# A change to a kernel

A Trainium2 kernel in raw Bass. Each change is traced through the code before it is run; then its result is given, and at the end why.

## The inputs

From the reference program:

~~~python
kernel_name = 'mk_lm_tower_d1_tok_ids768_r4_fb9ed2'
~~~

The reference program's inputs, by name, type and shape:

~~~text
x: int32 [32, 128]
mask_BS_i1_0: int32 [32, 128]
fside_BSS_graph: float32 [32, 128, 128]
L0_tok_tok_emb: float32 [30522, 192]
L0_tok_seg_emb: float32 [2, 192]
L0_tok_pos_emb: float32 [128, 192]
L0_tok_dense_w: float32 [192, 192]
L0_tok_dense_b: float32 [192]
L0_tok_ln_gamma: float32 [192]
L0_tok_ln_beta: float32 [192]
L0_attn_Wq: float32 [192, 768]
L0_attn_bq: float32 [768]
L0_attn_Wk: float32 [192, 768]
L0_attn_bk: float32 [768]
L0_attn_Wv: float32 [192, 768]
L0_attn_bv: float32 [768]
L0_attn_Wo: float32 [768, 192]
L0_attn_bo: float32 [192]
L0_ffn_Wr: float32 [8, 192]
L0_ffn_Wi: float32 [8, 768, 192]
L0_ffn_bi: float32 [8, 768]
L0_ffn_Wo: float32 [8, 192, 768]
L0_ffn_bo: float32 [8, 192]
~~~

## The kernel

This version passes the check below. Parts that the changes do not touch are left out, as marked.

~~~python
import concourse.bass as bass
from concourse import mybir
from contextlib import ExitStack
f32 = mybir.dt.float32
f32r = mybir.dt.float32r
bf16 = mybir.dt.bfloat16
i32 = mybir.dt.int32
u32 = mybir.dt.uint32
ALU = mybir.AluOpType
ACT = mybir.ActivationFunctionType
AX = mybir.AxisListType
P = 128
B, S, D = 32, 128, 192
DC = D // 2
NH, HD = 12, 64
A = NH * HD
HALF = 32
BAND = 2 * HALF + 1
G = 4
NG = B // G
SLOT = HALF + S
PITCH = NH * SLOT
HEAD_PAIRS = ((0, 4), (4, 6))
NE, F = 8, 768
FC = F // P
T = B * S
REGION = T + P
ROW = D + 2
NOWHERE = NE * REGION
TILES = (2 * T + NE * (P - 1)) // P
NO_TOKEN = 2 * T
CONSTANTS = 23
KC = 5
def wait_apart(eng, passed, sem, value):
    if not isinstance(value, int):
        value = eng.to_reg(value)
        eng.wait_ge(passed, 1)
    if not isinstance(value, int) or value > 0:
        eng.wait_ge(sem, value)
def exists(m):
    return not isinstance(m, int) or 0 <= m < B
def wait_count(eng, sem, value):
    if not isinstance(value, int) or value > 0:
        eng.wait_ge(sem, value)
def attention_block(nc, dram, route):
    x_ids, mask, graphT = dram["ids"], dram["mask"], dram["graphT"]
    out, shear, rows = dram["out"], dram["shear"], dram["rows"]
    ctx = ExitStack()
    with ctx:
        def sb(name, shape, dt=f32):
            return ctx.enter_context(nc.sbuf_tensor(name, shape, dt))
        def sem(name):
# ... lines 53 to 66 stand in the diff
        ident = sb("ident", [P, P])
        before = sb("before", [P, P], bf16)
        ones_bf = sb("ones_bf", [P, P], bf16)
        expert_i = sb("expert_i", [P, NE], i32)
        token_i = sb("token_i", [P, B], i32)
        expert_no = sb("expert_no", [P, NE])
        token_no = sb("token_no", [P, B])
        minus_half = sb("minus_half", [P, 1])
        ids = sb("ids", [P, B + G], i32)
        seg_i = sb("seg_i", [P, B + G], i32)
        seg_f = sb("seg_f", [P, B + G])
        ids4 = sb("ids4", [P, G], i32)
# ... lines 79 to 89 stand in the diff
        h_ve = sb("h_ve", [P, 1])
        h_rstd = sb("h_rstd", [P, 1])
        hn = sb("hn", [P, D])
# ... lines 93 to 100 left out
        h_res = sb("h_res", [P, B, D])
        xT = sb("xT", [P, 4, G * S], f32r)
        qT = sb("qT", [P, A // P, G * S])
        kT = sb("kT", [P, A // P, G * S])
        v = sb("v", [P, G, A])
        score = [sb(f"score{k}", [P, NH, S]) for k in range(2)]
        prob = [sb(f"prob{k}", [P, NH, S]) for k in range(2)]
# ... lines 108 to 114 left out
        probT = sb("probT", [P, NH, S])
        oT = sb("oT", [P, A // P, S])
# ... lines 117 to 140 left out
        ps_probT = [ctx.enter_context(nc.psum_tensor(f"ps_probT{i}", [P, 512], f32)) for i in range(2)]
        ps_o = ctx.enter_context(nc.psum_tensor("ps_o", [P, 1024], f32))
        ps_a = ctx.enter_context(nc.psum_tensor("ps_a", [P, 512], f32))
        ps_x = ctx.enter_context(nc.psum_tensor("ps_x", [P, 512], f32))
        ps_score = ps_s[:].rearrange("p (o i s) -> p o i s", o=2, s=S)
        ps_qk = [ps_s[:, 0:512], ps_s[:, 512:1024]]
        ps_oT = ps_o[:, 0:A].rearrange("p (c s) -> p c s", s=S)
        ps_attn = ps_o[:, A:A + D]
        ps_logits = ps_x[:, 0:NE]
        ps_rank = ps_x[:, 16:16 + NE]
        ps_total = ps_x[:, 32:32 + NE]
        ps_agg = ps_a[0:DC, 0:2 * S].rearrange("p (c s) -> p c s", s=S)
# ... lines 153 to 158 stand in the diff
        pad_zero = sem("pad_zero")
        setup_pool = sem("setup_pool")
        setup_dve = sem("setup_dve")
        w_hi = sem("w_hi")
        w_lo = sem("w_lo")
# ... lines 164 to 169 stand in the diff
        proj_mm = sem("proj_mm")
        h0_done = sem("h0_done")
        h0_rstd = sem("h0_rstd")
        hn_done = sem("hn_done")
        h1_done = sem("h1_done")
# ... lines 175 to 205 left out
        x2T_ev = sem("x2T_ev")
        logit_mm = sem("logit_mm")
        choice = sem("choice")
# ... lines 209 to 214 left out
        rowa_free = [sem(f"rowa_free{k}") for k in range(2)]
        rowb_free = [sem(f"rowb_free{k}") for k in range(2)]
        block = ctx.enter_context(nc.Block())
        def bcast(row):
            return bass.AP(row.tensor, row.offset, [[0, P]] + list(row.ap))
        def all_heads(stat, w=BAND):
            return stat[:].unsqueeze(2).broadcast_to([P, NH, w])
        @block.sync
# ... lines 223 to 237 stand in the diff
            sp.dma_start(w_router[:], dram["router"].rearrange("(c p) e -> p c e", p=DC)).then_inc(const_in, 16)
            sp.dma_start(w_o[:], dram["wo"].rearrange("(c p) e -> p c e", p=P)).then_inc(const_in, 16)
            sp.wait_ge(setup_pool, 1)
# ... lines 241 to 245 left out
            def store_h2(m, k):
                wait_apart(sp, setup_pool, h2_done, 3 * m + 1)
                sp.dma_start(out[bass.ds(m * S, S), :], h2[k % 2][:]).then_inc(out_free[k % 2], 16)
            def shift(c, k):
                wait_apart(sp, setup_pool, score_ev, 2 * c + 2)
                sp.dma_start(shear[0:P * PITCH].rearrange("(n h m) -> n h m", h=NH, m=SLOT)[:, :, HALF:SLOT],
                             score[k % 2][:]).then_inc(shear_out, 16)
                wait_apart(sp, setup_pool, shear_out, 16 * c + 16)
                wait_apart(sp, setup_pool, probT_mm, 3 * c - 3)
                sp.dma_start(prob[k % 2][:, :, 0:BAND],
                             bass.AP(shear.tensor, 0, [[PITCH + 1, P], [SLOT, NH], [1, BAND]])).then_inc(band_in, 16)
            def group(g):
                n = 4 * g
                if exists(n + 4):
                    for k in range(G):
                        wait_apart(sp, setup_pool, agg_mm, n + k + 1)
                        load_graph(n + 4 + k, k)
                for k in range(G):
# ... lines 264 to 266 left out
                    if exists(c - 1):
                        wait_apart(sp, setup_pool, band_in, 16 * c)
# ... lines 269 to 278 left out
        def _(pool):
            setup = [0]
            def made(ins):
                setup[0] += 1
                ins.then_inc(setup_pool, 1)
                pool.wait_ge(setup_pool, setup[0])
            made(pool.memset(prob[0][:], 0.0))
            made(pool.memset(ids[:, B:B + G], 0))
            pool.wait_ge(ids_in, 32)
            pool.tensor_copy(ids4[:], ids[:, 0:G]).then_inc(staged, 1)
            pool.wait_ge(staged, 1)
            def gather(k):
                pool.indirect_dma_start(tok[k][:], None, dram["tok_emb"],
# ... lines 292 to 294 left out
            made(pool.memset(seg_i[:, B:B + G], 0))
            made(pool.tensor_copy(seg_f[:], seg_i[:]))
            pool.tensor_copy(seg4[:], seg_f[:, 0:G]).then_inc(staged, 1)
            made(pool.memset(minus_half[:], -0.5))
            made(pool.memset(ident[:], 0.0))
            made(pool.affine_select(out=ident[:], in_=ident[:], compare_op=ALU.not_equal, fill=1.0, base=0,
# ... lines 301 to 307 left out
            made(pool.iota(token_i[:], pattern=[[S, B]], base=0, channel_multiplier=1))
            made(pool.tensor_copy(token_no[:], token_i[:]))
            made(pool.tensor_scalar(route[:], expert_no[:], float(REGION), None, ALU.mult))
            made(pool.memset(ones_bf[:], 1.0))
# ... lines 312 to 334 stand in the diff
                wait_apart(pool, setup_pool, done, 2 * n + 1)
                pool.tensor_tensor(out_[:], ve[:], minus_half[:], ALU.pow).then_inc(done, 1)
            def rstd0(a):
                rstd(h0_done, 3 * a + 3, h_mv, h_ve, h_rstd, 1e-12, h0_rstd, a)
            def affine(a, k):
                wait_apart(pool, setup_pool, hn_done, a + 1)
                pool.tensor_tensor(hg[:], hn[:], gamma[:], ALU.mult).then_inc(h1_done, 1)
                wait_apart(pool, setup_pool, h1_done, 2 * a + 1)
                pool.tensor_tensor(h1[k % 2][:], hg[:], beta[:], ALU.add).then_inc(h1_done, 1)
            def keep(a, k):
                wait_apart(pool, setup_pool, h1_done, 2 * a + 2)
                pool.tensor_tensor(h_res[:, bass.ds(a, 1), :].rearrange("p o d -> p (o d)"), h1[k % 2][:],
                                   attn_bo[:], ALU.add).then_inc(kept, 1)
            def rstd1_(a):
                rstd(h1_stat, 2 * a + 2, mv1, ve1, rstd1, 1e-5, h1_rstd, a)
            def low_part(a, k):
                wait_apart(pool, setup_pool, x_done, 3 * a + 3)
# ... lines 352 to 357 stand in the diff
                pool.tensor_copy(ids4[:], ids[:, bass.ds(4 * g + 8, G)]).then_inc(staged, 1)
                wait_apart(pool, setup_pool, staged, 2 * g + 5)
            def subtract_max(n, k):
                wait_apart(pool, setup_pool, max_done, 2 * n + 2)
# ... lines 362 to 365 left out
            def scatter(n, k):
                wait_apart(pool, setup_pool, placed, 9 * n + 9)
                pool.tensor_copy(row_a[k % 2][:, D + 1:D + 2], token_no[:, bass.ds(n, 1)]).then_inc(row_done, 1)
                wait_apart(pool, setup_pool, rowb_x, n + 1)
                pool.tensor_copy(row_b[k % 2][:, D + 1:D + 2], token_no[:, bass.ds(n, 1)]).then_inc(row_done, 1)
                wait_apart(pool, setup_pool, row_done, 2 * n + 2)
# ... lines 372 to 386 stand in the diff
                gather(k)
            def group(g):
                n = 4 * g
# ... lines 390 to 393 left out
                for k in range(G):
# ... lines 395 to 397 left out
                    if more and k == 0:
                        embed(a, 0)
                    if more and k:
                        low_part(a + (0, 0, 1, 3)[k], (0, 0, 1, 3)[k])
                    if more and k == 2:
                        affine(a + 2, 2)
                    if exists(c - 4):
                        scatter(c - 4, k)
                    if more and k < 2:
                        embed(a + k + 1, k + 1)
                        rstd0(a + k)
                        affine(a + k, k)
                    if more and k == 2:
                        rstd1_(a + 2)
                        rstd0(a + 3)
# ... lines 413 to 417 left out
                    if more and k == 1:
# ... lines 419 to 421 left out
                        embed(a + 3, 3)
                    if more and k == 2:
                        affine(a + 3, 3)
                        keep(a + 2, 2)
                        low_part(a + 2, 2)
                        rstd1_(a + 3)
                        keep(a + 3, 3)
# ... lines 429 to 439 left out
            for k in range(2):
                pool.wait_ge(rowa_free[k], 16 * (B // 2 + 1))
                pool.wait_ge(rowb_free[k], 16 * (B // 2 + 1))
        @block.scalar
        def _(act):
            for m, raw in (("q", qT), ("k", kT), ("v", v)):
                w, flat = dram["w" + m], raw[:].rearrange("p a b -> p (a b)")
                act.dma_start(flat[:, 0:A], w[0:P]).then_inc(w_in[m], 16)
                act.dma_start(flat[0:64, A:2 * A], w[P:D]).then_inc(w_in[m], 16)
                act.dma_start(flat[64:P, A:2 * A], w[0:64]).then_inc(w_in[m], 16)
# ... lines 450 to 460 stand in the diff
                               ACT.Copy).then_inc(xt_ev, 1)
            def high(m, raw):
                act.wait_ge(w_in[m], 16 * 6)
                act.activation(w_split[m][:, 0:3, :].rearrange("p c n -> p (c n)"),
                               raw[:].rearrange("p a b -> p (a b)")[:, 0:3 * A], ACT.Copy).then_inc(w_hi, 1)
                i = "qkv".index(m)
                for p in (64, 96):
                    act.activation(bias_hi[p:p + 1, i, :], bias_row[m][p:p + 1, :], ACT.Copy).then_inc(w_hi, 1)
            def qk(g, t):
                act.wait_ge(qk_mm[0], 6 * g + t + 1)
                j = 2 * t
                dst = (qT if j < 6 else kT)[:, j % 6, :]
                act.activation(dst, ps_qk[0], ACT.Copy).then_inc(qk_ev[0], 1)
            def v_low(n, k):
                act.wait_ge(v_mm[0], n + 1)
                act.activation(v[:, k, 0:A // 2], ps_v[0][:, 0:A // 2], ACT.Copy).then_inc(v_ev[0], 1)
            def scores(n, k, units=(0, 1)):
# ... lines 478 to 480 left out
                for u in units:
                    i0, i1 = HEAD_PAIRS[u]
                    act.wait_ge(score_mm, 2 * n + u + 1)
                    act.activation(by_bank[:, :, i0:i1, :], ps_score[:, :, 0:i1 - i0, :], ACT.Copy).then_inc(score_ev, 1)
            def exps(n, k):
# ... lines 486 to 488 left out
                act.activation(e_zero[:], band_max0[:], ACT.Exp, scale=-1.0).then_inc(exp_done, 1)
            def prob_t2(n, k):
                act.wait_ge(probT_mm, 3 * n + 3)
                act.activation(probT[:, 8:12, :], ps_probT[(3 * k + 2) % 2][:].rearrange("p (h s) -> p h s", s=S),
                               ACT.Copy).then_inc(probT2_ev, 1)
            def fill(n, k):
                act.wait_ge(norm_done, 5 * n + 4)
                act.activation(prob[k % 2][:, :, BAND:S], all_heads(p_zero, S - BAND), ACT.Copy).then_inc(fill_done, 1)
            def copy_row(n, k):
                act.wait_ge(x2_done, n + 1)
                act.wait_ge(rowb_free[k % 2], 8 * (n - k) + 16 * (k // 2) + 16)
                act.activation(row_b[k % 2][:, 0:D], row_a[k % 2][:, 0:D], ACT.Copy).then_inc(rowb_x, 1)
            def o_t(n, half):
                act.wait_ge(oT_mm, 2 * n + half + 1)
                c0, c1 = ((0, 4), (4, 6))[half]
                act.activation(oT[:, c0:c1, :], ps_oT[:, c0:c1, :], ACT.Copy).then_inc(oT_ev, 1)
            def x2_t(n):
                act.wait_ge(x2T_mm, n + 1)
                act.activation(x2T[:], ps_x2T, ACT.Copy).then_inc(x2T_ev, 1)
# ... lines 508 to 522 stand in the diff
                qk(0, t)
            def group(g):
                n = 4 * g
                a = n + 4
                more = exists(a)
# ... lines 528 to 538 stand in the diff
                        agg(a + (0, 1, 3)[k])
                    if exists(c - 2):
# ... lines 541 to 543 left out
                        x_t(a + 2, 2)
                    if exists(c - 2):
# ... lines 546 to 553 stand in the diff
                        qk(g + 1, 0)
                    if exists(c - 1):
# ... lines 556 to 568 stand in the diff
            group(NG - 1)
            group(NG)
        @block.vector
# ... lines 572 to 580 stand in the diff
                dve.bn_aggr(h_mv[:], h_stats[:]).then_inc(h0_done, 1)
            def norm0(a):
                dve.wait_ge(h0_rstd, 2 * a + 2)
                dve.tensor_scalar(hn[:], h0[:], h_mv[:, 0:1], h_rstd[:, 0:1], ALU.subtract, ALU.mult).then_inc(hn_done, 1)
            def stat1(a, k):
                dve.wait_ge(h1_done, 2 * a + 2)
                dve.bn_stats(stats1[:], h1[k % 2][:]).then_inc(h1_stat, 1)
                wait_apart(dve, setup_pool, h1_stat, 2 * a + 1)
                dve.bn_aggr(mv1[:], stats1[:]).then_inc(h1_stat, 1)
            def x_parts(a, k):
                dve.wait_ge(h1_rstd, 2 * a + 2)
                if k >= 2 or not isinstance(a, int):
                    dve.wait_ge(xt_mm, a - 1)
                cat = x_cat[k % 2][:].rearrange("p c s -> p (c s)")
                dve.tensor_scalar(cat[:, 0:D].bitcast(f32r), h1[k % 2][:], mv1[:, 0:1], rstd1[:, 0:1],
                                  ALU.subtract, ALU.mult).then_inc(x_done, 1)
                dve.tensor_scalar(cat[:, 2 * D:2 * D + 64].bitcast(f32r), h1[k % 2][:, P:D], mv1[:, 0:1], rstd1[:, 0:1],
                                  ALU.subtract, ALU.mult).then_inc(x_done, 1)
                dve.tensor_scalar(x_full[:], h1[k % 2][:], mv1[:, 0:1], rstd1[:, 0:1],
                                  ALU.subtract, ALU.mult).then_inc(x_done, 1)
            def low(m, raw):
                i = "qkv".index(m)
                flat = raw[:].rearrange("p a b -> p (a b)")
                dve.wait_ge(w_hi, 3 * i + 3)
                dve.tensor_tensor(w_split[m][:, 3, :], flat[:, 0:A], w_split[m][:, 0, :].bitcast(f32),
                                  ALU.subtract).then_inc(w_lo, 1)
                dve.tensor_tensor(w_split[m][0:64, 4, :], flat[0:64, A:2 * A], w_split[m][0:64, 1, :].bitcast(f32),
                                  ALU.subtract).then_inc(w_lo, 1)
                dve.memset(w_split[m][64:P, 4, :].bitcast(f32), 0.0).then_inc(w_lo, 1)
                dve.wait_ge(w_lo, 5 * i + 3)
                dve.tensor_copy(w_split[m][64:65, 4, :], bias_hi[64:65, i, :].bitcast(f32)).then_inc(w_lo, 1)
                dve.tensor_tensor(w_split[m][96:97, 4, :], bias_row[m][96:97, :], bias_hi[96:97, i, :].bitcast(f32),
                                  ALU.subtract).then_inc(w_lo, 1)
            def qk(g, t):
                dve.wait_ge(qk_mm[1], 6 * g + t + 1)
                j = 2 * t + 1
                dst = (qT if j < 6 else kT)[:, j % 6, :]
                dve.tensor_copy(dst, ps_qk[1]).then_inc(qk_ev[1], 1)
# ... lines 619 to 657 left out
            def choose(n):
                dve.wait_ge(logit_mm, n + 1)
                dve.tensor_copy(logits[:], ps_logits).then_inc(choice, 1)
                wait_apart(dve, setup_pool, choice, 8 * n + 1)
                dve.max(top[:], logits[:]).then_inc(choice, 1)
                wait_apart(dve, setup_pool, choice, 8 * n + 2)
                dve.max_index(top_i[:], top[:], logits[:]).then_inc(choice, 1)
                dve.wait_ge(choice, 8 * n + 3)
                dve.tensor_copy(top_f[:], top_i[:, 0:2]).then_inc(choice, 1)
                dve.wait_ge(choice, 8 * n + 4)
                dve.tensor_scalar(is_1[:], expert_no[:], top_f[:, 0:1], None, ALU.is_equal).then_inc(choice, 1)
                dve.tensor_scalar(is_2[:], expert_no[:], top_f[:, 1:2], None, ALU.is_equal).then_inc(choice, 1)
                dve.wait_ge(choice, 8 * n + 6)
                dve.tensor_tensor(is_any[:], is_1[:], is_2[:], ALU.add).then_inc(choice, 1)
                dve.tensor_tensor(gap[:], top[:, 1:2], top[:, 0:1], ALU.subtract).then_inc(choice, 1)
            def place(n, k):
                dve.wait_ge(rank_mm, n + 1)
                dve.wait_ge(rank_free, n + 1)
                dve.tensor_tensor(where[:], ps_rank, route[:], ALU.add).then_inc(placed, 1)
                dve.tensor_tensor(route[:], ps_total, route[:], ALU.add).then_inc(rank_free, 1)
                dve.wait_ge(placed, 9 * n + 1)
                dve.tensor_tensor(pick1[:], where[:], is_1[:], ALU.mult).then_inc(placed, 1)
                dve.tensor_tensor(pick2[:], where[:], is_2[:], ALU.mult).then_inc(placed, 1)
                dve.wait_ge(placed, 9 * n + 3)
                dve.tensor_reduce(pos_f[:, 0:1], pick1[:], AX.X, ALU.add).then_inc(placed, 1)
                dve.tensor_reduce(pos_f[:, 1:2], pick2[:], AX.X, ALU.add).then_inc(placed, 1)
                dve.wait_ge(placed, 9 * n + 5)
                dve.wait_ge(rowb_free[k % 2], 8 * (n - k) + 16 * (k // 2) + 16)
                dve.tensor_copy(pos[k % 2][:], pos_f[:]).then_inc(placed, 1)
                dve.wait_ge(e_gap_done, n + 1)
                dve.tensor_scalar(one_e[:], e_gap[:], 1.0, None, ALU.add).then_inc(placed, 1)
                dve.wait_ge(placed, 9 * n + 7)
                dve.reciprocal(row_a[k % 2][:, D:D + 1], one_e[:]).then_inc(placed, 1)
                dve.wait_ge(placed, 9 * n + 8)
                dve.tensor_tensor(row_b[k % 2][:, D:D + 1], row_a[k % 2][:, D:D + 1], e_gap[:], ALU.mult).then_inc(placed, 1)
# ... lines 693 to 706 stand in the diff
                n = 4 * g
                a = n + 4
                more = exists(a)
                for k in range(G):
                    c = n + k
# ... lines 712 to 730 stand in the diff
                        stat1(a + 2, 2)
# ... lines 732 to 747 stand in the diff
                        residual(a + 2, 2)
                    if more and k < 3:
                        stat1(a + first, first)
                    if more and k == 3:
                        for t in range(2, 6):
                            qk(g + 1, t)
# ... lines 754 to 756 left out
            group(NG - 1)
            group(NG)
# ... lines 759 to 784 stand in the diff
            TERMS = ((0, 0), (1, 1), (2, 2), (0, 3), (3, 4))
            def qk(g, j):
                bank, t = j % 2, j // 2
                if t == 0:
                    pe.wait_ge(xt_ev, 4 * g + 4)
                if t:
                    pe.wait_ge(qk_ev[bank], 6 * g + t)
                elif not isinstance(g, int) or g:
                    pe.wait_ge(score_ev, 8 * g)
                m = "q" if j < 6 else "k"
                for i, (cx, cw) in enumerate(TERMS):
                    mm = pe.matmul(ps_qk[bank], w_split[m][:, cw, (j % 6) * P:(j % 6 + 1) * P], xT[:, cx, :],
                                   start=i == 0, stop=i == KC - 1)
                mm.then_inc(qk_mm[bank], 1)
            def values(n, k, half):
                for i, (cx, cw) in enumerate(TERMS):
                    mm = pe.matmul(ps_v[half][:, 0:A // 2], xT[:, cx, k * S:(k + 1) * S],
                                   w_split["v"][:, cw, half * (A // 2):(half + 1) * (A // 2)],
                                   start=i == 0, stop=i == KC - 1)
                mm.then_inc(v_mm[half], 1)
            def values_low(n, k, mixed):
                pe.wait_ge(h0_done, 3 * mixed - 2)
                if exists(n - 4):
                    pe.wait_ge(x2T_ev, n - 3)
                values(n, k, 0)
            def values_high(n, k, turned):
                pe.wait_ge(xt_ev, turned)
# ... lines 812 to 814 left out
            def scores(g, k, u):
# ... lines 816 to 822 left out
                for i in range(i0, i1):
                    for o in range(2):
                        mm = pe.matmul(ps_score[:, o, i - i0, :], qT[64 * o:64 * o + 64, i, k * S:(k + 1) * S],
                                       kT[64 * o:64 * o + 64, i, k * S:(k + 1) * S], start=True, stop=True)
                mm.then_inc(score_mm, 1)
            def turn_prob(n, k, u):
# ... lines 829 to 836 left out
                for h in range(4 * u, 4 * u + 4):
                    mm = pe.transpose(ps_probT[i % 2][:, (h % 4) * S:(h % 4 + 1) * S], prob[k % 2][:, h, :], ident[:])
                mm.then_inc(probT_mm, 1)
            def weigh(n, k, u):
# ... lines 841 to 849 left out
                for h in range(4 * u, 4 * u + 4):
                    r = 64 * (h % 2)
                    mm = pe.matmul(ps_oT[r:r + 64, h // 2, :], v[:, k, h * HD:(h + 1) * HD], probT[:, h, :],
                                   start=True, stop=True)
                if u:
                    mm.then_inc(oT_mm, 1)
            def output(n):
                pe.wait_ge(oT_ev, 2 * n + 2)
                for c in range(A // P):
                    mm = pe.matmul(ps_attn, oT[:, c, :], w_o[:, c, :], start=c == 0, stop=c == A // P - 1)
                mm.then_inc(attn_mm, 1)
            def turn_x2(n, k, mixed):
                pe.wait_ge(x2_done, n + 1)
                pe.wait_ge(h0_done, 3 * mixed - 2)
                if exists(n + 3):
                    pe.wait_ge(v_ev[0], n + 4)
                for c in range(2):
                    mm = pe.transpose(ps_x2T[:, c, :], row_a[k % 2][:, c * DC:(c + 1) * DC], ident[:])
                mm.then_inc(x2T_mm, 1)
            def router(n, turned):
                pe.wait_ge(x2T_ev, n + 1)
                pe.wait_ge(xt_ev, turned)
                if exists(n + 3):
                    pe.wait_ge(v_ev[1], n + 4)
                pe.wait_ge(rank_free, n + 1)
                for c in range(2):
                    mm = pe.matmul(ps_logits, x2T[:, c, :], w_router[:, c, :], start=c == 0, stop=c == 1)
                mm.then_inc(logit_mm, 1)
            def rank(n):
# ... lines 879 to 892 stand in the diff
            pe.wait_ge(w_lo, 15)
            def group(g):
                n = 4 * g
                a = n + 4
                more = exists(a)
                for k in range(G):
# ... lines 899 to 907 stand in the diff
                    if exists(c):
                        scores(g, k, 0)
                    if exists(c - 4):
                        rank(c - 4)
                    if exists(c):
                        values_low(c, k, mixed[k])
                    if exists(c - 2):
# ... lines 915 to 951 stand in the diff
                group(g)
            group(NG - 1)
            group(NG)
def expert_block(nc, dram, route):
    out, rows = dram["out"], dram["rows"]
    ctx = ExitStack()
    with ctx:
        def sb(name, shape, dt=f32):
            return ctx.enter_context(nc.sbuf_tensor("ffn_" + name, shape, dt))
        def sem(name):
            return ctx.enter_context(nc.semaphore("ffn_" + name))
        w_in = sb("w_in", [DC + 1, NE, 2, F])
        w_out = sb("w_out", [P, NE, FC, D])
        out_b = sb("out_b", [P, NE, D])
        ident = sb("ident2", [P, P])
# ... lines 967 to 997 left out
        ps_xT = ctx.enter_context(nc.psum_tensor("ps_xT", [P, 512], f32))
        ps_h = [ctx.enter_context(nc.psum_tensor(f"ps_h{k}", [P, 1024], f32)) for k in range(2)]
        ps_hT = ctx.enter_context(nc.psum_tensor("ps_hT", [P, 1024], f32))
        ps_y = ctx.enter_context(nc.psum_tensor("ps_y", [P, 512], f32))
# ... lines 1002 to 1043 left out
        def _(pool):
# ... lines 1045 to 1061 left out
            def add(t, k):
# ... lines 1063 to 1160 left out
        def _(pe):
            pe.wait_ge(made_d, DVE_MADE)
            def turn_x(t, k, kx):
                pe.wait_ge(x_in[kx], 16 * (t // RING) + 16 if isinstance(t, int) else 4 * (t - kx) + 16)
                for c in range(2):
                    mm = pe.transpose(ps_xT[0:DC, (2 * k + c) * P:(2 * k + c + 1) * P], x[kx][:, c * DC:(c + 1) * DC], ident[:])
                mm.then_inc(xT_mm, 1)
            def up(t, k):
                e = pe.value_load(expert_of[0:1, bass.ds(t, 1)], min_val=0, max_val=NE - 1)
                pe.wait_ge(xT_ev, t + 1)
                for c0, c1 in ((0, 512), (512, F)):
                    for c in range(2):
                        rows_ = DC + c
                        mm = pe.matmul(ps_h[k][:, c0:c1], xT[k][0:rows_, c, :],
# ... lines 1175 to 1177 left out
            def turn_h(t, k):
                for half, (c0, c1) in enumerate(((0, 4), (4, 6))):
                    if half == 0:
                        pe.wait_ge(gelu_done, t + 1)
                    for c in range(c0, c1):
                        mm = pe.transpose(ps_hT[:, c * P:(c + 1) * P], h[k][:, c * P:(c + 1) * P], ident[:])
                    mm.then_inc(hT_mm, 1)
            def down(t, k):
                e = pe.value_load(expert_of[0:1, bass.ds(t, 1)], min_val=0, max_val=NE - 1)
                for c in range(FC):
                    if c in (0, 4):
                        pe.wait_ge(hT_ev, 2 * t + (1 if c == 0 else 2))
                    mm = pe.matmul(ps_y[:, k * 256:k * 256 + D], hT[:, c, :],
# ... lines 1191 to 1219 left out
def kernel(x, mask_BS_i1_0, fside_BSS_graph, L0_tok_tok_emb, L0_tok_seg_emb, L0_tok_pos_emb, L0_tok_dense_w,
# ... lines 1221 to 1226 left out
    def turned(a, *axes):
# ... lines 1228 to 1240 left out
    dram = {n: nc.dram_tensor(f"in_{n}", a.shape, mb.dt.from_np(a.dtype), kind="ExternalInput").ap()
            for n, a in arrays.items()}
    dram["out"] = nc.dram_tensor("out_rows", (T, D), f32, kind="ExternalOutput").ap()
    dram["shear"] = nc.dram_tensor("shear", (P * PITCH + HALF,), f32, kind="Internal").ap()
    dram["rows"] = nc.dram_tensor("rows", (NOWHERE + P, ROW), f32, kind="Internal").ap()
# ... lines 1246 to 1248 left out
~~~

## The check

Each version is built for the chip and then run in the instruction-level simulator with its race detector on. The run must end, and the outputs must be finite and agree with the reference within bounds. A version can fail by a data race, a semaphore race, a deadlock, NaN or inf, wrong values, a read of memory that it has not written, or a refusal by the build. The simulator fills memory that was never written with NaN and refuses most reads of bytes that still belong to an earlier tile.

## Change 1, to the kernel above

~~~diff
--- before.py
+++ after.py
@@ -53,14 +53,13 @@
             return ctx.enter_context(nc.semaphore(name))
         w_split = {m: sb(f"w{m}_split", [P, KC, A], f32r) for m in "qkv"}
         w_o = sb("w_o", [P, A // P, D])
-        w_dense = sb("w_dense", [DC, 2, D])
+        w_dense = sb("w_dense", [DC + 1, 2, D])
         w_router = sb("w_router", [DC, 2, NE])
         bias_row = {m: sb(f"bias_{m}", [P, A]) for m in "qkv"}
         bias_hi = sb("bias_hi", [P, 3, A], f32r)
         seg0_pos = sb("seg0_pos", [P, D])
         seg_diff = sb("seg_diff", [P, D])
         seg0 = sb("seg0", [P, D])
-        dense_b = sb("dense_b", [P, D])
         gamma = sb("gamma", [P, D])
         beta = sb("beta", [P, D])
         attn_bo = sb("attn_bo", [P, D])
@@ -79,11 +78,10 @@
         seg4 = sb("seg4", [P, G])
         tok = [sb(f"tok{k}", [P, D]) for k in range(G)]
         graph = [sb(f"graph{k}", [P, S]) for k in range(G)]
-        seg_part = sb("seg_part", [P, D])
-        seg_part2 = sb("seg_part2", [P, D])
+        seg_part = [sb(f"seg_part{k}", [P, D]) for k in range(2)]
+        seg_pos = [sb(f"seg_pos{k}", [P, D]) for k in range(2)]
         emb = [sb(f"emb{k}", [P, D]) for k in range(2)]
-        emb_b = [sb(f"emb_b{k}", [P, D]) for k in range(2)]
-        aggT = sb("aggT", [DC, 2, S])
+        aggT = sb("aggT", [DC + 1, 2, S])
         h0 = sb("h0", [P, D])
         h_stats = sb("h_stats", [P, 6])
         h_mv = sb("h_mv", [P, 2])
@@ -153,6 +151,8 @@
         ps_x2T = ps_agg
         ps_proj = ps_a[:, 2 * S:2 * S + D]
         ps_v = [ps_a, ps_x]
+        emb_in = sem("emb_in")
+        dense_in = sem("dense_in")
         const_in = sem("const_in")
         ids_in = sem("ids_in")
         w_in = {m: sem(f"w{m}_in") for m in "qkv"}
@@ -164,6 +164,7 @@
         graph_in = [sem(f"graph_in{k}") for k in range(G)]
         tok_in = [sem(f"tok_in{k}") for k in range(G)]
         staged = sem("staged")
+        seg_done = sem("seg_done")
         emb_done = sem("emb_done")
         agg_mm = sem("agg_mm")
         agg_ev = sem("agg_ev")
@@ -223,15 +224,16 @@
         def _(sp):
             sp.dma_start(ids[:, 0:B], x_ids).then_inc(ids_in, 16)
             sp.dma_start(seg_i[:, 0:B], mask).then_inc(ids_in, 16)
-            sp.dma_start(seg0_pos[:], dram["pos_emb"]).then_inc(const_in, 16)
-            sp.dma_start(seg0[:], bcast(dram["seg_emb"][0])).then_inc(const_in, 16)
-            sp.dma_start(seg_diff[:], bcast(dram["seg_emb"][1])).then_inc(const_in, 16)
-            sp.dma_start(dense_b[:], bcast(dram["dense_b"])).then_inc(const_in, 16)
+            sp.dma_start(seg0_pos[:], dram["pos_emb"]).then_inc(emb_in, 16)
+            sp.dma_start(seg0[:], bcast(dram["seg_emb"][0])).then_inc(emb_in, 16)
+            sp.dma_start(seg_diff[:], bcast(dram["seg_emb"][1])).then_inc(emb_in, 16)
             def load_graph(n, k):
                 sp.dma_start(graph[k][:], graphT[n]).then_inc(graph_in[k], 16)
-            for k in range(G):
+            load_graph(0, 0)
+            sp.dma_start(w_dense[0:DC], dram["dense_w"].rearrange("(c p) e -> p c e", p=DC)).then_inc(dense_in, 16)
+            sp.dma_start(w_dense[DC:DC + 1, 1, :], dram["dense_b"].rearrange("(o n) -> o n", o=1)).then_inc(dense_in, 16)
+            for k in range(1, G):
                 load_graph(k, k)
-            sp.dma_start(w_dense[:], dram["dense_w"].rearrange("(c p) e -> p c e", p=DC)).then_inc(const_in, 16)
             sp.dma_start(gamma[:], bcast(dram["ln_gamma"])).then_inc(const_in, 16)
             sp.dma_start(beta[:], bcast(dram["ln_beta"])).then_inc(const_in, 16)
             sp.dma_start(attn_bo[:], bcast(dram["attn_bo"])).then_inc(const_in, 16)
@@ -312,23 +314,18 @@
             made(pool.memset(before[:], 1.0))
             made(pool.affine_select(out=before[:], in_=before[:], compare_op=ALU.is_ge, fill=0.0, base=-1,
                                     pattern=[[1, P]], channel_multiplier=-1))
-            pool.wait_ge(const_in, 16 * 10)
+            pool.wait_ge(emb_in, 16 * 3)
             made(pool.tensor_tensor(seg0_pos[:], seg0_pos[:], seg0[:], ALU.add))
             made(pool.tensor_tensor(seg_diff[:], seg_diff[:], seg0[:], ALU.subtract))
             assert setup[0] == CONSTANTS
-            for i, free in enumerate(rowa_free + rowb_free):
-                pool.dma_start(rows[NOWHERE + i:NOWHERE + i + 1, 0:P], ident[0:1, :]).then_inc(free, 16)
             def embed(a, k):
                 wait_apart(pool, setup_pool, agg_mm, a - 1)
                 wait_apart(pool, setup_pool, h0_done, 3 * a - 5)
-                pool.tensor_scalar(seg_part[:], seg_diff[:], seg4[:, k:k + 1], None, ALU.mult).then_inc(emb_done, 1)
-                wait_apart(pool, setup_pool, emb_done, 4 * a + 1)
-                pool.tensor_tensor(seg_part2[:], seg_part[:], seg0_pos[:], ALU.add).then_inc(emb_done, 1)
-                wait_apart(pool, setup_pool, emb_done, 4 * a + 2)
+                wait_apart(pool, setup_pool, seg_done, a + 1)
+                pool.tensor_tensor(seg_pos[k % 2][:], seg_part[k % 2][:], seg0_pos[:], ALU.add).then_inc(emb_done, 1)
+                wait_apart(pool, setup_pool, emb_done, 2 * a + 1)
                 wait_apart(pool, setup_pool, tok_in[k], 4 * (a - k) + 16)
-                pool.tensor_tensor(emb[k % 2][:], tok[k][:], seg_part2[:], ALU.add).then_inc(emb_done, 1)
-                wait_apart(pool, setup_pool, emb_done, 4 * a + 3)
-                pool.tensor_tensor(emb_b[k % 2][:], emb[k % 2][:], dense_b[:], ALU.add).then_inc(emb_done, 1)
+                pool.tensor_tensor(emb[k % 2][:], tok[k][:], seg_pos[k % 2][:], ALU.add).then_inc(emb_done, 1)
             def rstd(var_sem, value, mv, ve, out_, eps, done, n):
                 wait_apart(pool, setup_pool, var_sem, value)
                 pool.tensor_scalar(ve[:], mv[:, 1:2], eps, None, ALU.add).then_inc(done, 1)
@@ -352,6 +349,7 @@
                 flat = x_cat[k % 2][:].rearrange("p c s -> p (c s)")
                 pool.tensor_tensor(flat[:, D:2 * D], x_full[:], flat[:, 0:D], ALU.subtract).then_inc(x_lo, 1)
             def stage_seg(g):
+                wait_apart(pool, setup_pool, seg_done, 4 * g + 4)
                 pool.tensor_copy(seg4[:], seg_f[:, bass.ds(4 * g + 4, G)]).then_inc(staged, 1)
                 wait_apart(pool, setup_pool, staged, 2 * g + 4)
             def stage_ids(g):
@@ -372,15 +370,24 @@
                 for row, free, c in ((row_a, rowa_free, 0), (row_b, rowb_free, 1)):
                     pool.indirect_dma_start(rows, bass.IndirectOffsetOnAxis(ap=pos[k % 2][:, c:c + 1], axis=0),
                                             row[k % 2][:], None).then_inc(free[k % 2], 16)
-            pool.wait_ge(staged, 2)
-            for k in range(G):
-                embed(k, k)
-                rstd0(k)
-                affine(k, k)
-                rstd1_(k)
-                low_part(k, k)
-                keep(k, k)
-            pool.wait_ge(emb_done, 4 * G)
+            for k in range(G + 2):
+                if k < G:
+                    embed(k, k)
+                if 0 < k <= G:
+                    rstd0(k - 1)
+                if k == 1:
+                    pool.wait_ge(const_in, 16 * 5)
+                if 1 < k:
+                    rstd1_(k - 2)
+                if 0 < k <= G:
+                    affine(k - 1, k - 1)
+                if 1 < k:
+                    low_part(k - 2, k - 2)
+                if 0 < k <= G:
+                    keep(k - 1, k - 1)
+            for i, free in enumerate(rowa_free + rowb_free):
+                pool.dma_start(rows[NOWHERE + i:NOWHERE + i + 1, 0:P], ident[0:1, :]).then_inc(free, 16)
+            pool.wait_ge(emb_done, 2 * G)
             pool.tensor_copy(ids4[:], ids[:, G:2 * G]).then_inc(staged, 1)
             pool.wait_ge(staged, 3)
             for k in range(G):
@@ -450,11 +457,14 @@
                 act.dma_start(flat[:, 2 * A:3 * A], w[64:D]).then_inc(w_in[m], 16)
                 for p in (64, 96):
                     act.dma_start(bias_row[m][p:p + 1, :], dram["b" + m].rearrange("(o n) -> o n", o=1)).then_inc(w_in[m], 16)
+            def segment(a, k):
+                wait_count(act, emb_done, 2 * a - 3)
+                act.activation(seg_part[k % 2][:], seg_diff[:], ACT.Copy, scale=seg4[:, k:k + 1]).then_inc(seg_done, 1)
             def agg(a):
                 act.wait_ge(agg_mm, a + 1)
                 if not isinstance(a, int) or a:
                     act.wait_ge(proj_mm, a)
-                act.activation(aggT[:], ps_agg, ACT.Copy).then_inc(agg_ev, 1)
+                act.activation(aggT[0:DC], ps_agg, ACT.Copy).then_inc(agg_ev, 1)
             def x_t(a, k):
                 act.wait_ge(xt_mm, a + 1)
                 act.activation(xT[:, :, k * S:(k + 1) * S], ps_x[:].rearrange("p (c s) -> p c s", s=S),
@@ -508,15 +518,21 @@
             def exp_gap(n):
                 act.wait_ge(choice, 8 * n + 8)
                 act.activation(e_gap[:], gap[:], ACT.Exp).then_inc(e_gap_done, 1)
+            act.wait_ge(setup_pool, CONSTANTS)
+            act.wait_ge(staged, 2)
+            segment(0, 0)
+            segment(1, 1)
             agg(0)
             high("q", qT)
+            segment(2, 2)
             agg(1)
+            high("k", kT)
+            segment(3, 3)
+            agg(2)
             x_t(0, 0)
-            high("k", kT)
-            agg(2)
+            high("v", v)
+            agg(3)
             x_t(1, 1)
-            agg(3)
-            high("v", v)
             x_t(2, 2)
             x_t(3, 3)
             for t in range(6):
@@ -528,11 +544,18 @@
                 for k in range(G):
                     c = n + k
                     k1, k2, k3 = (k + 3) % G, (k + 2) % G, (k + 1) % G
+                    if more and k == 0:
+                        act.wait_ge(staged, 2 * g + 4)
+                        segment(a, 0)
+                    if more and k < 3:
+                        segment(a + k + 1, k + 1)
                     if exists(c):
                         scores(c, k, (0,))
                         v_low(c, k)
                     if exists(c - 1):
                         exps(c - 1, k1)
+                    if exists(c - 3):
+                        x2_t(c - 3)
                     if exists(c):
                         scores(c, k, (1,))
                     if more and k < 3:
@@ -546,8 +569,6 @@
                         o_t(c - 2, 1)
                     if more and k:
                         x_t(a + (0, 0, 1, 3)[k], (0, 0, 1, 3)[k])
-                    if exists(c - 3):
-                        x2_t(c - 3)
                     if more and k == 1:
                         agg(a + 2)
                     if more and k == 3:
@@ -556,13 +577,10 @@
                         fill(c - 1, k1)
                     if exists(c - 3):
                         copy_row(c - 3, k3)
-                    if more and k == 3:
-                        for t in range(1, 5):
-                            qk(g + 1, t)
-                    if exists(c - 3):
                         exp_gap(c - 3)
                     if more and k == 3:
-                        qk(g + 1, 5)
+                        for t in range(1, 6):
+                            qk(g + 1, t)
             group(0)
             with act.Fori(1, NG - 1) as g:
                 group(g)
@@ -572,9 +590,8 @@
         def _(dve):
             def residual(a, k):
                 dve.wait_ge(proj_mm, a + 1)
-                dve.wait_ge(emb_done, 4 * a + 4)
                 wait_count(dve, hn_done, a)
-                dve.tensor_tensor(h0[:], ps_proj, emb_b[k % 2][:], ALU.add).then_inc(h0_done, 1)
+                dve.tensor_tensor(h0[:], ps_proj, emb[k % 2][:], ALU.add).then_inc(h0_done, 1)
                 dve.wait_ge(h0_done, 3 * a + 1)
                 dve.bn_stats(h_stats[:], h0[:]).then_inc(h0_done, 1)
                 wait_apart(dve, setup_pool, h0_done, 3 * a + 2)
@@ -693,14 +710,19 @@
             dve.sem_inc(rank_free, 1)
             for s_ in out_free:
                 dve.sem_inc(s_, 16)
+            dve.memset(aggT[DC:DC + 1], 1.0).then_inc(setup_dve, 1)
             dve.wait_ge(setup_pool, CONSTANTS)
-            for k in range(G):
-                residual(k, k)
-                norm0(k)
-                stat1(k, k)
-                x_parts(k, k)
-                if k < 3:
-                    low("qkv"[k], (qT, kT, v)[k])
+            for k in range(G + 1):
+                if k < G:
+                    residual(k, k)
+                if k:
+                    stat1(k - 1, k - 1)
+                if k < G:
+                    norm0(k)
+                if k:
+                    x_parts(k - 1, k - 1)
+                if k in (1, 2, 3):
+                    low("qkv"[k - 1], (qT, kT, v)[k - 1])
             for t in range(6):
                 qk(0, t)
             def group(g):
@@ -712,19 +734,19 @@
                     k1, k2, k3 = (k + 3) % G, (k + 2) % G, (k + 1) % G
                     if exists(c - 1):
                         maximum(c - 1, k1)
-                    if more and k:
-                        x_parts(a + (0, 0, 1, 3)[k], (0, 0, 1, 3)[k])
                     if exists(c - 2):
                         prob_t(c - 2, k2, 0)
                         prob_t(c - 2, k2, 1)
-                    if more and k == 2:
-                        norm0(a + 2)
                     if exists(c - 4):
                         place(c - 4, k)
                     if exists(c - 3):
                         norm2(c - 3, k3)
+                    if more and k == 2:
+                        norm0(a + 2)
                     if exists(c):
                         v_high(c, k)
+                    if more and k:
+                        x_parts(a + (0, 0, 1, 3)[k], (0, 0, 1, 3)[k])
                     if exists(c - 1):
                         normalise(c - 1, k1)
                     if more and k == 2:
@@ -732,16 +754,16 @@
                     if more and k < 3:
                         first = (0, 1, 3)[k]
                         residual(a + first, first)
+                    if exists(c - 3):
+                        choose(c - 3)
                     if more and k == 3:
                         qk(g + 1, 0)
+                    if more and k < 3:
+                        norm0(a + first)
                     if exists(c - 2):
                         residual2(c - 2, k2)
-                    if more and k < 3:
-                        norm0(a + first)
                     if more and k == 3:
                         qk(g + 1, 1)
-                    if exists(c - 3):
-                        choose(c - 3)
                     if more and k == 2:
                         x_parts(a + 2, 2)
                     if more and k == 1:
@@ -759,26 +781,28 @@
         @block.tensor
         def _(pe):
             def mix(a, k, c):
-                pe.wait_ge(emb_done, 4 * a + 3)
+                pe.wait_ge(emb_done, 2 * a + 2)
                 pe.wait_ge(graph_in[k], 4 * (a - k) + 16)
                 wait_count(pe, h0_done, 3 * a - 2)
                 if c is not None:
                     pe.wait_ge(v_ev[0], c + 1)
                     if exists(c - 3):
-                        pe.wait_ge(x2T_ev, c - 3 + (k == 2))
+                        pe.wait_ge(x2T_ev, c - 2)
                 for c in range(2):
                     mm = pe.matmul(ps_agg[:, c, :], emb[k % 2][:, c * DC:(c + 1) * DC], graph[k][:], start=True, stop=True)
                 mm.then_inc(agg_mm, 1)
             def project(a):
                 pe.wait_ge(agg_ev, a + 1)
                 for c in range(2):
-                    mm = pe.matmul(ps_proj, aggT[:, c, :], w_dense[:, c, :], start=c == 0, stop=c == 1)
+                    mm = pe.matmul(ps_proj, aggT[0:DC + c, c, :], w_dense[0:DC + c, c, :], start=c == 0, stop=c == 1)
                 mm.then_inc(proj_mm, 1)
             def turn_x(a, k, c=None):
                 pe.wait_ge(x_lo, a + 1)
                 wait_count(pe, xt_ev, a)
                 if c is not None:
                     pe.wait_ge(v_ev[1], c + 1)
+                    if exists(c - 3):
+                        pe.wait_ge(choice, 8 * c - 23)
                 for c in range(4):
                     mm = pe.transpose(ps_x[:, c * S:(c + 1) * S], x_cat[k % 2][:, c, :], ident[:])
                 mm.then_inc(xt_mm, 1)
@@ -879,14 +903,16 @@
                 pe.wait_ge(choice, 8 * n + 7)
                 pe.matmul(ps_rank, before[:], is_any[:], start=True, stop=True)
                 pe.matmul(ps_total, ones_bf[:], is_any[:], start=True, stop=True).then_inc(rank_mm, 1)
-            pe.wait_ge(const_in, 16 * 10)
             pe.wait_ge(setup_pool, CONSTANTS)
-            for k in range(G):
-                mix(k, k, None)
-                project(k)
-                if k:
-                    turn_x(k - 1, k - 1)
-            turn_x(3, 3)
+            pe.wait_ge(setup_dve, 1)
+            pe.wait_ge(dense_in, 32)
+            for k in range(G + 2):
+                if k < G:
+                    mix(k, k, None)
+                    project(k)
+                if 1 < k:
+                    turn_x(k - 2, k - 2)
+            pe.wait_ge(const_in, 16 * 5)
             pe.wait_ge(w_lo, 10)
             for j in range(12):
                 qk(0, j)
@@ -899,9 +925,7 @@
                     c = n + k
                     k2, k3 = (k + 2) % G, (k + 1) % G
                     mixed = [a + j for j in (0, 1, 3, 4)] if more else [B] * 4
-                    mixed_after = [a + j for j in (1, 2, 4, 4)] if more else [B] * 4
                     turned = [a + j for j in (0, 0, 1, 2)] if more else [B] * 4
-                    turned_after = [a + j for j in (0, 1, 2, 4)] if more else [B] * 4
                     if exists(c - 2):
                         turn_prob(c - 2, k2, 0)
                         turn_prob(c - 2, k2, 1)
@@ -915,37 +939,36 @@
                         weigh(c - 2, k2, 0)
                     if exists(c):
                         values_high(c, k, turned[k])
+                    if exists(c - 3):
+                        turn_x2(c - 3, k3, mixed[k])
+                    if exists(c):
                         scores(g, k, 1)
                     if more and k < 3:
                         mix(a + (0, 1, 3)[k], (0, 1, 3)[k], c)
-                    if more and k == 3:
-                        turn_x(a + 2, 2, c)
                     if exists(c - 2):
                         turn_prob(c - 2, k2, 2)
+                    if exists(c - 3):
+                        router(c - 3, turned[k])
+                    if exists(c - 2):
                         weigh(c - 2, k2, 1)
                     if more and k < 3:
                         project(a + (0, 1, 3)[k])
+                    if more and k == 3:
+                        turn_x(a + 2, 2, c)
                     if exists(c - 2):
                         weigh(c - 2, k2, 2)
                     if more and k:
                         turn_x(a + (0, 0, 1, 3)[k], (0, 0, 1, 3)[k], c)
-                    if exists(c - 3):
-                        turn_x2(c - 3, k3, mixed_after[k])
                     if more and k == 3:
                         qk(g + 1, 0)
                         qk(g + 1, 1)
                     if exists(c - 2):
                         output(c - 2)
-                    if more and k == 3:
-                        qk(g + 1, 2)
                     if more and k == 1:
                         mix(a + 2, 2, c)
-                    if exists(c - 3):
-                        router(c - 3, turned_after[k])
-                    if more and k == 1:
                         project(a + 2)
                     if more and k == 3:
-                        for j in range(3, 12):
+                        for j in range(2, 12):
                             qk(g + 1, j)
             group(0)
             with pe.Fori(1, NG - 1) as g:
~~~

### Trace

1. The diff, in order.
   - Shapes: `w_dense` becomes [97,2,D] and `aggT` [97,2,S]. `dense_b`, `seg_part2` and `emb_b` go. `seg_part` and `seg_pos` become pairs.
   - Semaphores: `emb_in`, `dense_in` and `seg_done` are new.
   - SP: embedding DMAs use `emb_in`, dense ones `dense_in`. `const_in` keeps five.
   - Pool: `embed` has two ops (`emb_done` by 2), `stage_seg` waits on `seg_done`, the prologue is pipelined, and the dummy row DMAs move later.
   - ACT: `segment` is new, the prologue is reordered, `x2_t` moves ahead of `scores(c,k,(1,))`, and qk and `exp_gap` are reordered.
   - DVE: `residual` reads `emb`, a row of ones is set, and `x_parts`, `norm0` and `choose` move.
   - PE: `project` uses 97 rows for c=1. `turn_x2` and `router` move ahead of `mix`/`turn_x`. `turn_x` gains `choice`. `mixed_after` and `turned_after` go.

2. Space and counts. SBUF per partition loses 768+768+1536 bytes and gains 768+1536, so it shrinks. `const_in` now covers gamma, beta, attn_bo, router and w_o, which is 80. `emb_in` totals 48 and `dense_in` 32. Every wait takes the full total, as the Trainium skill's DMA page requires.

3. Is the folded bias right? For c=1, `aggT[0:97,1,:]` meets `w_dense[0:97,1,:]`. Row 96 of the left operand is 1.0, and row 96 of the right is the bias. For c=0 only rows 0:96 are read, so the unwritten `w_dense[96,0]` stays untouched. ACT writes `aggT[0:DC]` and never row 96. The memset starts at partition 96 and PE waits `setup_dve` 1. No other increment of `setup_dve` is printed, and the left-out lines cannot be checked.

4. Is `activation(..., ACT.Copy, scale=seg4[:, k:k+1])` legal? The ScalarE page allows a per-partition [128,1] scale. ACT waits `setup_pool` CONSTANTS (`seg_diff` final) and `staged` 2 (`seg4` written). In group g it waits 2g+4. Prologue stagings are 1, 2, 3, so `stage_seg(0)` is the fourth. Correct.

5. Counts of `embed`. `embed(a)` waits `seg_done` a+1. `segment(a)` waits `emb_done` 2a-3, the first op of `embed(a-2)`: 1 for a=2, 3 for a=3. `mix(a)` waits 2a+2. `residual(a)` reads `emb` after `proj_mm` a+1, which follows that wait. Reuse of `emb` is held by `h0_done` 3a-5, the first increment of `residual(a-2)`, and by `agg_mm` a-1. `stage_seg(g)` waits 4g+4, so all old readers of `seg4` are done.

6. Can the prologue stall? Pool trip 2: embed(2) needs segment(2), which ACT issues after high q and needs only `emb_done` 1. Then come rstd0(1), rstd1_(0), affine(1), low_part(0), keep(1). DVE trip 1 gives residual(1), stat1(0), norm0(1), x_parts(0), each fed by an earlier Pool item. PE trip 2 does project(2) with agg(2), then turn_x(0). ACT then does x_t(0), high v, agg(3). DVE trip 3 starts with residual(3), which needs agg(3), and `low("v")` wants `w_hi` 9 from before agg(3). No cycle.

7. Single buffers in the prologue. `hn`: affine(k-1) precedes rstd0(k) on Pool, and norm0(k) waits for the latter. `x_full`: low_part(k-2) precedes rstd1_(k-1), for which x_parts(k-1) waits. `mv1`: stat1(k) follows x_parts(k-1) on DVE, and its `bn_aggr` waits on `h1_stat` for its own `bn_stats`, which is issued behind x_parts(k-1). `h1`: affine(k) waits norm0(k), behind x_parts(k-2). Gamma is first read in affine(0), after `const_in` 80. All held.

8. Bank `ps_a` in a steady trip. values_low(c) and turn_x2(c-3) both wait `h0_done` 3*mixed-2. Mixed is a, a+1, a+3, a+4 for k=0..3, which covers every project already issued, since turn_x2 now precedes this trip's mix. turn_x2 also waits `v_ev[0]` c+1. `mix` waits `x2T_ev` c-2, so x2_t(c-3) has read the bank. With k=1, mix(a+2) waits residual(a+1). No collision.

9. Bank `ps_x`. router(c-3) waits `v_ev[1]` c+1, `rank_free` c-2 and `xt_ev` turned, with turned a, a, a+1, a+2, which equals the x tiles turned so far. turn_x then waits `choice` 8c-23 = 8(c-3)+1, the copy that reads the logits.
   Now turn_x comes after router, and the next `rank` waits only for `choice`. Can rank write while ACT's x_t still reads? After k=3, qk waits for all `xt_ev`. After k=1, project(a+2) waits on agg(a+2), which ACT runs after x_t(a). After k=2, output(c-2) is no help, because o_t(c-2,1) precedes x_t(a+1). The next trip's turn_prob(c-1) reads columns that `fill(c-1)` writes, and ACT runs fill after x_t(a+1). Its wait lies in left-out lines 829 to 836, but the data dependence requires it, and rank comes behind turn_prob. ScalarE is strict FIFO. This rests on that wait.

10. Steady deadlock, k=1. Pool low_part(a) waits for x_parts(a), now behind norm2(c-3) and v_high(c). v_high needs values_high(c), ready on PE. Does norm2 need a Pool op placed after low_part? Those lines are left out. The residual2 that feeds norm2(c-3) ended a trip earlier, so its rstd fits there.
    subtract_max(c-1) must precede rstd0(a+k) on Pool, because residual already stood behind normalise.
    embed(a+3) at k=1 waits for segment(a+3), at the head of ACT's k=2. ACT's remaining k=1 work needs embed(a+2), choose(c-3) and copy_row's inputs, none behind embed(a+3) in the printed code.

11. k=3. ACT's x_t(a+2) stands before o_t(c-2,1). PE's turn_x(a+2) stands after weigh 1 and before weigh 2, and needs choose(c-3), which waits only on DVE work and router. x_parts(a+3) wants `xt_mm` a+2, reached at k=2. DVE's first qk before residual2 matches PE's qk 0 and 1 before output. PE's qk 2 waits for ACT's qk(g+1,0), which stands ahead of fill. Progress holds.

12. `choose` before residual2: place(c-4) has already read `is_1`, `is_2` and `e_gap` on DVE, and waited for `rank_mm` before `is_any` is rewritten. `x2T` is rewritten only after turn_x2(c-3), which PE issues behind router(c-4).

13. Dummy row DMAs still give each free semaphore its first 16 before any scatter. `ident` is constant by then, and the final count 16*(B//2+1) is unchanged.

14. Weighing. No fault is met in the printed lines. The riskiest access is rank's write to `ps_x` after x_t(a+1), closed by turn_prob's need for fill. Second is Pool's unseen order around norm2. The forecast is that the version passes.

Verdict before the run: it passes the check (chance of passing: 80 in 100).

### Result

The version passed the check.

## Why change 1 passed

A near version failed with a data race:

~~~text
RaceCondition: Single-core race (core 0)
READ(gamma) without proper synchronization with prior op WRITE(gamma) that updates const_in to 16, but this READ only waited on const_in >= 0. The prior op is SDMA packets on HWDGE queue of SP (qSPDynamicHW) engines 0,1,2,3,4,5,6,7,8,9,10,11,12,13,14,15 (#11 on engine 0).
Prior Instruction I-63 :  SP DMACopy out=[dt.float32@gamma_set:[[192, 128], [1, 192]]] in=[dt.float32@in_ln_gamma_set:[[0, 128], [1, 192]]] queue=qSPDynamicHW mode=Copy oob_is_err=True cce_op=AluOpType.bypass single_packet=False ant_dge_precooked=True  update:S[const_in]+=16
[cut]
~~~

From that version to this one:

~~~diff
--- before.py
+++ after.py
@@ -376,4 +376,6 @@
                 if 0 < k <= G:
                     rstd0(k - 1)
+                if k == 1:
+                    pool.wait_ge(const_in, 16 * 5)
                 if 1 < k:
                     rstd1_(k - 2)
@@ -527,9 +529,9 @@
             high("k", kT)
             segment(3, 3)
+            agg(2)
             x_t(0, 0)
-            agg(2)
-            x_t(1, 1)
             high("v", v)
             agg(3)
+            x_t(1, 1)
             x_t(2, 2)
             x_t(3, 3)
~~~

The easiest place to break is the split of the constant loads. Before the change, Pool's setup waited `pool.wait_ge(const_in, 16 * 10)`, a count that included `gamma` and `beta`. After it, setup waits only `pool.wait_ge(emb_in, 16 * 3)`, which covers `seg0_pos`, `seg0` and `seg_diff`. Yet Pool's `affine` still reads `gamma` and `beta`, and `keep` reads `attn_bo`.

The new `if k == 1: pool.wait_ge(const_in, 16 * 5)` stands ahead of `affine(0, 0)`, the first of those reads. Its total of 80 is all five loads left on `const_in`: `gamma`, `beta`, `attn_bo`, `w_router` and `w_o`.

The near version lacks that line. It also differs in ACT's prologue: it runs `x_t(0, 0)` ahead of `agg(2)` and `x_t(1, 1)` ahead of `agg(3)`. PE issues `turn_x(0, 0)` only after `project(2)`, which waits for `agg(2)`, so by the printed order that version would also deadlock; the message does not report this, and it concerns only `gamma`. Its message names SP's DMA write of `gamma` against a read that "only waited on const_in >= 0". The message does not print the reading instruction. It is likely Pool's `pool.tensor_tensor(hg[:], hn[:], gamma[:], ALU.mult)`, the read of `gamma` that the printed code shows.

The deciding rule comes from the DMA page: only the full completion count shows that data has landed, so a read is ordered once it stands behind a wait for that count, either the reading engine's own or one on another engine whose later work it waits for. PE's own `const_in` wait gives Pool no such order. The pass settles nothing about the chip.

The trace in hindsight. The forecast was right. Step 2 with step 7 decided it: five loads make 80, and "Gamma is first read in affine(0), after `const_in` 80". Step 6 follows the second repaired point, ACT's `agg(2)` ahead of `x_t(0, 0)`, and finds no cycle. Step 14 ranked the `ps_x` write as riskiest and left the gamma wait, the one shown to break, unranked. Step 9 rested on the unseen wait in `turn_prob`, step 10 on the unseen Pool order and norm2 lines, and step 3 on unseen increments of `setup_dve`. The pass shows that the checker found no race or deadlock there; it does not show which unseen line orders each pair.

To carry over. When loads are split from one semaphore onto several, list for each engine every buffer it still reads, and find, ahead of the first read, a wait for the full count of the semaphore that now carries the load, on that engine or on one whose later work it waits for (as ACT reads `seg_diff` behind `setup_pool`).
